# A change to a kernel

A Trainium2 kernel in raw Bass. Each change is traced through the code before it is run; then its result is given, and at the end why.

## The inputs

From the reference program:

~~~python
kernel_name = 'mk_decoder_postln_d1_seqx_r4_9c9e71'
~~~

The reference program's inputs, by name, type and shape:

~~~text
x: float32 [4, 512, 1024]
ctx_4096: float32 [4, 1601, 1024]
L0_attn_w_down: float32 [128, 1024]
L0_attn_b_down: float32 [128]
L0_attn_w_up: float32 [1024, 128]
L0_attn_b_up: float32 [1024]
L0_attn_gate1: float32 []
L0_attn_hy_in_w: float32 [552, 128]
L0_attn_hy_conv_w: float32 [288, 1, 7]
L0_attn_hy_conv_b: float32 [288]
L0_attn_hy_dt_bias: float32 [4]
L0_attn_hy_A_log: float32 [4]
L0_attn_hy_D: float32 [4]
L0_attn_hy_fcD_w: float32 [4, 256]
L0_attn_hy_norm_w: float32 [256]
L0_attn_hy_out_w: float32 [128, 256]
L0_xattn_Wq_d: float32 [1024, 128]
L0_xattn_W_qk: float32 [128, 1024]
L0_xattn_Wkv_d: float32 [1024, 64]
L0_xattn_Wv_u: float32 [64, 1024]
L0_ffn_gate_w: int32 [1024, 3584]
L0_ffn_gate_z: int32 [8, 3584]
L0_ffn_gate_s: float32 [8, 3584]
L0_ffn_up_w: int32 [1024, 3584]
L0_ffn_up_z: int32 [8, 3584]
L0_ffn_up_s: float32 [8, 3584]
L0_ffn_down_w: int32 [3584, 1024]
L0_ffn_down_z: int32 [28, 1024]
L0_ffn_down_s: float32 [28, 1024]
~~~

## The kernel

This version passes the check below. Parts that the changes do not touch are left out, as marked.

~~~python
import concourse.bass as bass
from concourse import mybir
from contextlib import ExitStack
F32 = mybir.dt.float32
F32R = mybir.dt.float32r
I32 = mybir.dt.int32
ALU = mybir.AluOpType
ACT = mybir.ActivationFunctionType
AX = mybir.AxisListType.X
P = 128
L, NB = 4, 512
TOK = L * NB
HID = 1024
KC = HID // P
QT = NB // P
NT = TOK // P
DM, DIN, DST, NH, HD, TAPS = 128, 256, 16, 4, 64, 7
CONV = DIN + 2 * DST
ZD = DIN + 2 * NH
RING = 4
def mixer(nc, d, x1):
    with ExitStack() as ctx:
        def sb(name, shape, dt=F32):
            return ctx.enter_context(nc.sbuf_tensor(name, shape, dt))
        def sem(name):
            return ctx.enter_context(nc.semaphore("a_" + name))
        T, V, S, G, Q = nc.tensor, nc.vector, nc.scalar, nc.gpsimd, nc.sync
# ... lines 28 to 33 left out
        s_x, s_xc, s_tr, s_xst, s_fcd = (sem(n) for n in ("x", "xc", "tr", "xst", "fcd"))
# ... lines 35 to 39 left out
        ident = sb("a_ident", [P, P])
# ... lines 41 to 82 left out
        ps = [ctx.enter_context(nc.psum_tensor(f"a_ps{k}", [P, 512], F32)) for k in range(8)]
# ... lines 84 to 89 left out
        MIXES = (3, 0, 1, 2)
        CHUNKS = [(l, b) for b in MIXES for l in reversed(range(L))]
        OUTS = (0, 1, 3, 2)
        def sync():
            for dst, src in ((wd, d["wd"]), (bd, d["bd"])):
                Q.dma_start(dst[:], src).then_inc(first, 16)
            for l in range(2):
                Q.dma_start(xt[:, l, :, :], d["xT"][:, :, l * NB:(l + 1) * NB]).then_inc(xin[l], 16)
            for dst, src in ((ident, d["ident"]), (wzd, d["wzd"]), (wx, d["wx"]), (cw, d["cw"].partition_broadcast(P)),
                             (cb, d["cb"]), (dtb, d["dtb"].partition_broadcast(P)),
                             (alog, d["alog"].partition_broadcast(P)), (dres, d["dres"].partition_broadcast(P)),
                             (fcd, d["fcd"]), (nw, d["nw"]), (wo, d["wo"]), (wup, d["wup"]),
                             (bup, d["bup"].partition_broadcast(P)), (g1, d["g1"].partition_broadcast(P))):
                Q.dma_start(dst[:], src).then_inc(small, 16)
            for l in range(2, L):
                Q.wait_ge(s_down, l - 1)
                Q.dma_start(xt[:, l % 2, :, :], d["xT"][:, :, l * NB:(l + 1) * NB]).then_inc(xin[l % 2], 16)
            Q.wait_ge(s_down, L)
            for t in range(NT):
                if t >= RING:
                    Q.wait_ge(s_out, t - RING + 1)
                Q.dma_start(xr[:, t % RING, :], d["x"][t * P:(t + 1) * P, :]).then_inc(xres[t % RING], 16)
            for r in range(RING):
                Q.wait_ge(stored[r], NT // RING * 16)
        def tensor():
# ... lines 115 to 124 left out
            def channels_first(i, k):
                l, b = CHUNKS[k]
                T.wait_ge(s_xc, i * NT + k + 1)
                if k >= 2:
                    T.wait_ge(s_xst, i * NT + k - 1)
                else:
                    T.wait_ge(s_dt, (i + 1) * NT)
                for c in range(2):
                    ins = T.transpose(ps[k % 2][:, c * P:(c + 1) * P], xc[:, l, b, c * P:(c + 1) * P], ident[:, :])
                ins.then_inc(s_tr, 1)
            def x_fcd(i, k):
                l, b = CHUNKS[k]
                t = l * QT + b
                T.wait_ge(s_xst, i * NT + k + 1)
                for c in range(2):
                    ins = T.matmul(ps[2][:, t * NH:(t + 1) * NH], xst[:, c, t * P:(t + 1) * P], fcd[:, c, :],
                                   start=(c == 0), stop=(c == 1))
                return ins
            for i in range(2):
                if i:
                    T.wait_ge(s_u, QT)
                for t in range(NT):
                    if t >= 4:
                        T.wait_ge(s_dt, i * NT + t - 3)
                    T.matmul(ps[t % 4][:, 0:ZD], u[:, t * P:(t + 1) * P], wzd[:, :], start=True, stop=True).then_inc(s_z, 1)
                for k, (l, b) in enumerate(CHUNKS):
                    t = l * QT + b
# ... lines 152 to 157 left out
                    T.matmul(px[:, 0:CONV], ones_r[:, :], cbh[:, :], start=False, stop=False)
                    T.matmul(px[:, 0:CONV], ones_r[:, :], cbl[:, :], start=False, stop=True).then_inc(s_x, 1)
                    if k >= 2:
                        channels_first(i, k - 2)
# ... lines 162 to 194 left out
        def scalar():
            S.wait_ge(first, 32)
            for l in range(L):
                S.wait_ge(s_down, l + 1)
                S.activation(u[:, l * NB:(l + 1) * NB], ps[l][:, :], ACT.Gelu, bias=bd[:, :]).then_inc(s_gelu, 1)
            S.wait_ge(small, 14 * 16)
            S.wait_ge(s_clamp, 1)
# ... lines 202 to 204 left out
            for i in range(2):
# ... lines 206 to 216 left out
                def channels_first(k):
                    l, b = CHUNKS[k]
                    t = l * QT + b
                    S.wait_ge(s_tr, i * NT + k + 1)
                    S.copy(xst[:, :, t * P:(t + 1) * P],
                           ps[k % 2][:, 0:2 * P].rearrange("p (c k) -> p c k", c=2)).then_inc(s_xst, 1)
# ... lines 223 to 229 left out
                def rms_norm(n):
                    b = OUTS[n]
                    if b == MIXES[0]:
                        S.wait_ge(s_yzg, i + 1)
                    else:
                        S.wait_ge(s_yz, i * 3 + MIXES.index(b))
                    for l in range(L):
                        ins = S.activation(sz[:, l, b, :], y[:, l, b, :], ACT.Square, accum_out=ss[:, b * L + l:b * L + l + 1])
                    ins.then_inc(s_sq, 1)
                    S.wait_ge(s_mean, i * QT + n + 1)
                    S.activation(rs[:, b * L:(b + 1) * L], rs[:, b * L:(b + 1) * L], ACT.Sqrt).then_inc(s_root, 1)
                def project_out(n):
                    b = OUTS[n]
                    if n == 0:
                        S.wait_ge(s_fcd, i + 1)
                    for z in range(2):
                        S.wait_ge(s_turn, i * 2 * QT + 2 * n + z + 1)
                        S.copy(xst_v[:, :, 2 * z:2 * z + 2, b, :],
                               ps[z][:, :].rearrange("p (c l k) -> p c l k", c=2, l=2)).then_inc(s_turned, 1)
                    S.wait_ge(s_proj, i * QT + n + 1)
                    S.copy(by_group(u[:, :])[:, :, b, :], ps[6 + n % 2][:, :].rearrange("p (l k) -> p l k", l=L)).then_inc(s_u, 1)
                rms_norm(0)
                project_out(0)
# ... lines 253 to 256 left out
            def std(t):
                S.wait_ge(s_var, t + 1)
                S.activation(rstd[:, t % RING:t % RING + 1], rstd[:, t % RING:t % RING + 1], ACT.Sqrt).then_inc(s_std, 1)
            def normalise(t):
                r = t % RING
                if t >= RING:
                    S.wait_ge(stored[r], 16 * (t // RING))
                S.wait_ge(s_nmr, t + 1)
                S.activation(xo[:, r, :], xr[:, r, :], ACT.Identity, bias=nmr[:, r:r + 1], scale=rstd[:, r:r + 1]).then_inc(s_out, 1)
                S.wait_ge(s_out, t + 1)
                S.dma_start(x1[t * P:(t + 1) * P, :], xo[:, r, :]).then_inc(stored[r], 16)
# ... lines 268 to 272 left out
        def vector():
            n = 0
            def own(ins):
                nonlocal n
                n += 1
                ins.then_inc(s_own, 1)
            for l in range(L):
                V.wait_ge(s_gelu, l + 1)
                V.tensor_copy(xmid[:, l * NB:(l + 1) * NB], u[:, l * NB:(l + 1) * NB]).then_inc(s_xmid, 1)
            V.memset(ones[:, :], 1.0).then_inc(s_ones, 1)
            V.wait_ge(small, 14 * 16)
# ... lines 284 to 372 left out
                def rms_norm(k):
                    b = OUTS[k]
                    r = slice(b * L, (b + 1) * L)
                    V.wait_ge(s_sq, i * QT + k + 1)
                    V.tensor_scalar(rs[:, r], ss[:, r], 1.0 / DIN, 1e-5, ALU.mult, ALU.add).then_inc(s_mean, 1)
                    V.wait_ge(s_root, i * QT + k + 1)
                    own(V.reciprocal(rs[:, r], rs[:, r]))
                    V.wait_ge(s_own, n)
                    V.tensor_tensor(y[:, :, b, :], y[:, :, b, :], rs[:, r].unsqueeze(2).broadcast_to([P, L, DIN]),
                                    ALU.mult).then_inc(s_normed, 1)
# ... lines 383 to 393 left out
            def project(t):
                nonlocal n
                r = t % RING
                V.wait_ge(s_bup, t + 1)
                V.wait_ge(s_up, t + 1)
                for k in range(2):
                    sl = slice(k * 512, (k + 1) * 512)
                    V.scalar_tensor_tensor(out=xr[:, r, sl], in0=xr[:, r, sl], scalar=2.0, in1=ps[2 * r + k][:, :],
                                           op0=ALU.mult, op1=ALU.add).then_inc(s_res, 1)
                for k in range(2):
                    V.wait_ge(s_res, 2 * t + k + 1)
                    own(V.bn_stats(stats[:, r, k, :], xr[:, r, k * 512:(k + 1) * 512]))
                V.wait_ge(s_own, n)
                if t >= RING:
                    V.wait_ge(s_out, t - RING + 1)
                own(V.bn_aggr(mv[:, r, :], stats[:, r, :, :].rearrange("p a b -> p (a b)")))
                V.wait_ge(s_own, n)
                V.tensor_scalar(rstd[:, r:r + 1], mv[:, r, 1:2], 1e-5, None, ALU.add).then_inc(s_var, 1)
            def normalise(t):
                r = t % RING
                V.wait_ge(s_std, t + 1)
                own(V.reciprocal(rstd[:, r:r + 1], rstd[:, r:r + 1]))
                V.wait_ge(s_own, n)
                V.scalar_tensor_tensor(out=nmr[:, r:r + 1], in0=mv[:, r, 0:1], scalar=-1.0, in1=rstd[:, r:r + 1],
                                       op0=ALU.mult, op1=ALU.mult).then_inc(s_nmr, 1)
# ... lines 419 to 423 left out
        def gpsimd():
            n = 0
            G.wait_ge(s_half, 1)
            for i in range(2):
# ... lines 428 to 431 left out
                for s in range(L):
                    xs = xc[:, s, b, 0:DIN].rearrange("p (h e) -> p h e", h=NH).unsqueeze(1).broadcast_to([P, L, NH, HD])
                    ws = mm[:, b, :, s, :].unsqueeze(3).broadcast_to([P, L, NH, HD])
                    dst = (y[:, :, b, :] if s == 0 else tmpg[:, :, :]).rearrange("p t (h e) -> p t h e", h=NH)
                    G.tensor_tensor(dst, xs, ws, ALU.mult).then_inc(s_pool, 1)
                    n += 1
# ... lines 438 to 452 left out
NKV = 1601
NKT = -(-NKV // P)
KPAD = NKT * P
HEADS, LAT = 16, 64
NKC = -(-NKV // 512)
KCHUNK = [min(512, NKV - 512 * n) for n in range(NKC)]
GROUPS = [4, 4, 4, 1]
TURNS = [g for s in (0, 2) for g in (*((s + z, 1, k) for z in (0, 1) for k in range(3)), (s, 2, 3))]
NTURN = len(TURNS)
UNITS = QT
NHEAD = L * HEADS
def attention(nc, d, x1, x2):
    with ExitStack() as ctx:
        def sb(name, shape, dt=F32):
            return ctx.enter_context(nc.sbuf_tensor(name, shape, dt))
        def sem(name):
            return ctx.enter_context(nc.semaphore("b_" + name))
        T, V, S, G, Q = nc.tensor, nc.vector, nc.scalar, nc.gpsimd, nc.sync
        small, later_in, xin, cin, stored = sem("small"), sem("later"), sem("xin"), [sem("cin0"), sem("cin1")], sem("stored")
        s_zero, s_y0 = sem("zero"), sem("y0")
        s_kv, s_kh, s_kl = sem("kv"), sem("kh"), sem("kl")
        s_xt, s_xa, s_xd, s_cqp, s_cq, s_cnp, s_cn = (sem(n) for n in ("xt", "xt_act", "xt_dve", "cq_ps", "cq", "cn_ps", "cn"))
        s_wq, s_q, s_qh, s_ql = sem("wq"), sem("q"), sem("qh"), sem("ql")
        s_sa, s_sb, s_ma, s_mb, s_nm, s_ex = (sem(n) for n in ("sa", "sb", "max_a", "max_b", "nm", "ex"))
        s_tr, s_ph, s_pl, s_pv, s_ot = (sem(n) for n in ("tr", "ph", "pl", "pv", "ot"))
        s_sm, s_rd, s_op, s_yo, s_ya = (sem(n) for n in ("sm", "rd", "out_ps", "yo", "ya"))
        s_own, s_var, s_std, s_norm = sem("vector_own"), sem("var"), sem("std"), sem("norm")
        ident = sb("b_ident", [P, P])
        wqd = sb("b_wqd", [P, KC, P])
        wkv = sb("b_wkv", [P, KC, P])
        wqk = sb("b_wqk", [P, HEADS, LAT])
        wqs = sb("b_wqs", [P, 2, 2, LAT])
        wv = sb("b_wv", [P, HEADS * LAT])
        cx = sb("b_cx", [P, 2, KC, 512])
        xn = sb("b_xn", [P, QT, HID])
        xT = sb("b_xT", [P, KC, NB])
        cq = sb("b_cq", [P, NB])
        y = sb("b_y", [P, QT, HID])
        kh = sb("b_kh", [P, KPAD], F32R)
        kl = sb("b_kl", [P, KPAD], F32R)
        cn = sb("b_cn", [P, NKT, P], F32R)
        qs = [sb(f"b_qs{j}", [P, NB], F32R) for j in range(2)]
        pr = [sb(f"b_pr{q}", [P, KPAD]) for q in range(UNITS)]
        pth = [sb(f"b_pth{j}", [P, NKT, 2 * P], F32R) for j in range(2)]
        ptl = [sb(f"b_ptl{j}", [P, NKT, 2 * P], F32R) for j in range(2)]
        ot = sb("b_ot", [P, NB])
        yo = sb("b_yo", [P, 2, QT, LAT])
        mx = sb("b_mx", [P, 2])
        nm = sb("b_nm", [P, 2])
        den = sb("b_den", [P, 2, QT, 2])
        rd = sb("b_rd", [P, 2, QT])
        stats = sb("b_stats", [P, QT, 2, 6])
        mv = sb("b_mv", [P, QT, 2])
        rstd = sb("b_rstd", [P, QT])
        sc = ctx.enter_context(nc.psum_tensor("b_sc", [P, 4 * 512], F32))
        tp = [ctx.enter_context(nc.psum_tensor(f"b_tp{k}", [P, 512], F32)) for k in range(3)]
        po = ctx.enter_context(nc.psum_tensor("b_po", [P, 512], F32))
        x1_v = x1.rearrange("(b q p) f -> b p q f", b=L, p=P)
        x2_v = x2.rearrange("(b q p) f -> b p q f", b=L, p=P)
        def turn_of(g, e):
            u, units, k = TURNS[e]
            return u, units, k, GROUPS[k], u // 2
        def sync():
            for dst, src in ((wkv, d["wkv"]), (ident, d["ident"])):
                Q.dma_start(dst[:], src).then_inc(small, 16)
            for b in range(L):
                for n in range(NKC):
                    if n == 2:
                        if b:
                            Q.wait_ge(s_y0, b)
                            Q.wait_ge(s_xt, b * KC)
                        Q.dma_start(xn[:, :, :], x1_v[b, :, :, :]).then_inc(xin, 16)
                    if b * NKC + n >= 2:
                        Q.wait_ge(s_kv, b * NKC + n - 1)
                    Q.dma_start(cx[:, n % 2, :, 0:KCHUNK[n]], d["ctxT"][b, :, :, n * 512:n * 512 + KCHUNK[n]]).then_inc(cin[n % 2], 16)
            Q.wait_ge(stored, 16 * L)
        def tensor():
            T.wait_ge(small, 32)
            def project(g):
                T.wait_ge(s_wq, g + 1)
                if g % HEADS:
                    T.wait_ge(s_pl, (g - 1) * NTURN + 1)
                T.matmul(tp[0][:, :], wqs[:, g % 2, :, :].rearrange("p a e -> p (a e)"), cq[:, :],
                         start=True, stop=True).then_inc(s_q, 1)
            def turn(g, e):
                u, units, k, ng, s = turn_of(g, e)
                T.wait_ge(s_ex, (g * UNITS + u + units) * 2)
                if k in (1, 2):
                    if u or g % HEADS:
                        T.wait_ge(s_pl, g * NTURN + e - (3 if e in (1, 2, 8, 9) else 2))
                elif k == 3:
                    T.wait_ge(s_pl, g * NTURN + e - 2)
                elif u == 1 or u == 3:
                    if u == 1 and g % HEADS < HEADS - 1:
                        T.wait_ge(s_ql, g + 2)
                    elif u == 1:
                        T.wait_ge(s_pl, g * NTURN + 1)
                    elif u == 3 and g % HEADS:
                        T.wait_ge(s_yo, g)
                    else:
                        T.wait_ge(s_pl, g * NTURN + 8)
                elif u == 2:
                    T.wait_ge(s_pl, g * NTURN + 7)
                elif g % HEADS:
                    T.wait_ge(s_pl, g * NTURN)
                else:
                    T.wait_ge(s_ql, g + 1)
                n = 0
                for z in range(units):
                    for c in range(4 * k, 4 * k + ng):
                        ins = T.transpose(tp[k % 3][:, n * P:(n + 1) * P], pr[u + z][:, c * P:(c + 1) * P], ident[:, :])
                        n += 1
                ins.then_inc(s_tr, 1)
            def weigh(g, s, part):
                if part == 0:
                    if g:
                        T.wait_ge(s_ot, g)
                    T.wait_ge(s_pl, g * NTURN + 7 * (s + 1))
                for n in range(part * NKT, (part + 1) * NKT):
                    t, src = n // 2, (pth, ptl)[n % 2]
                    ins = T.matmul(po[:, s * 256:(s + 1) * 256], cn[:, t, :], src[s][:, t, :],
                                   start=(n == 0), stop=(n == 2 * NKT - 1))
                if part == 1:
                    ins.then_inc(s_pv, 1)
            def output(g):
                T.wait_ge(s_ot, g + 1)
                if g % HEADS < HEADS - 1:
                    T.wait_ge(s_pl, (g + 1) * NTURN + 8)
                else:
                    T.wait_ge(s_pl, (g + 1) * NTURN)
                h = g % HEADS
                for q in range(QT):
                    ins = T.matmul(tp[0][:, q * LAT:(q + 1) * LAT], ot[:, q * P:(q + 1) * P],
                                   wv[:, h * LAT:(h + 1) * LAT], start=True, stop=True)
                ins.then_inc(s_op, 1)
            for b in range(L):
                if b:
                    T.wait_ge(s_yo, b * HEADS)
                for n in range(NKC):
                    w = KCHUNK[n]
                    T.wait_ge(cin[n % 2], 16 * (b * 2 + n // 2 + 1))
                    for c in range(KC):
                        ins = T.matmul(sc[:, n * 512:n * 512 + w], wkv[:, c, :], cx[:, n % 2, c, 0:w],
                                       start=(c == 0), stop=(c == KC - 1))
                    ins.then_inc(s_kv, 1)
                T.wait_ge(xin, 16 * (b + 1))
                for c in range(KC):
                    if c >= 2:
                        T.wait_ge(s_xd if c % 2 else s_xa, b * KC // 2 + c // 2)
                    for q in range(QT):
                        ins = T.transpose(tp[c % 2][:, q * P:(q + 1) * P], xn[:, q, c * P:(c + 1) * P], ident[:, :])
                    ins.then_inc(s_xt, 1)
                T.wait_ge(later_in, 48)
                T.wait_ge(s_xa, (b + 1) * KC // 2)
                T.wait_ge(s_xd, (b + 1) * KC // 2)
                for c in range(KC):
                    ins = T.matmul(po[:, :], wqd[:, c, :], xT[:, c, :], start=(c == 0), stop=(c == KC - 1))
                ins.then_inc(s_cqp, 1)
                for k in range(len(GROUPS)):
                    T.wait_ge(s_kl, b * NKC + k + 1)
                    if k == 0:
                        T.wait_ge(s_zero, 1)
                    if k >= 2:
                        T.wait_ge(s_cn, b * 4 + k - 1)
                    for t in range(4 * k, 4 * k + GROUPS[k]):
                        for z, src in enumerate((kh, kl)):
                            ins = T.transpose(tp[k % 2][:, (t - 4 * k) * P + z * LAT:(t - 4 * k) * P + (z + 1) * LAT],
                                              src[0:LAT, t * P:(t + 1) * P].bitcast(F32), ident[0:LAT, 0:LAT])
                    ins.then_inc(s_cnp, 1)
                T.wait_ge(s_cq, b + 1)
                T.wait_ge(s_cn, (b + 1) * 4)
                g0 = b * HEADS
                project(g0)
                for g in range(g0, g0 + HEADS):
                    for q in range(UNITS):
                        u = g * UNITS + q
                        if q == 0:
                            T.wait_ge(s_ql, g + 1)
                        for half in range(2):
                            if u:
                                T.wait_ge(s_ex, 2 * u - 1 + half)
                            for n in (2 * half, 2 * half + 1):
                                w = KCHUNK[n] + KCHUNK[n] % 2
                                for z, k in enumerate((kh, kl)):
                                    ins = T.matmul(sc[:, n * 512:n * 512 + w], qs[g % 2][:, q * P:(q + 1) * P],
                                                   k[:, n * 512:n * 512 + w], start=(z == 0), stop=(z == 1))
                            ins.then_inc(s_sb if half else s_sa, 1)
                        first = g == g0
                        if q:
                            for k in range(3):
                                turn(g, TURNS.index((q - 1, 1, k)))
                        elif not first:
                            for k in range(3):
                                turn(g - 1, TURNS.index((UNITS - 1, 1, k)))
                        if q == 3:
                            weigh(g, 0, 0)
                        elif not first:
                            weigh(g - 1, *((0, 1), (1, 0), (1, 1))[q])
                        if q == 0 and not first:
                            turn(g - 1, NTURN - 1)
                        if q == 1 and g < g0 + HEADS - 1:
                            project(g + 1)
                        if q == 2:
                            turn(g, NTURN // 2 - 1)
                        if q == 3 and not first:
                            output(g - 1)
                for e in range(TURNS.index((UNITS - 1, 1, 0)), NTURN):
                    turn(g, e)
                weigh(g, 0, 1)
                weigh(g, 1, 0)
                weigh(g, 1, 1)
                output(g)
        def scalar():
            for dst, src in ((wqd, d["wqd"]), (wqk, d["wqk"]), (wv, d["wv"])):
                S.dma_start(dst[:], src).then_inc(later_in, 16)
            def project(g):
                S.wait_ge(s_q, g + 1)
                S.copy(qs[g % 2][:, :], tp[0][:, :]).then_inc(s_qh, 1)
            def turn(g, e):
                u, units, k, ng, s = turn_of(g, e)
                S.wait_ge(s_tr, g * NTURN + e + 1)
                if e % 7 == 0 and g:
                    S.wait_ge(s_pv, 2 * (g - 1) + s + 1)
                if units == 2:
                    S.copy(pth[s][:, 4 * k, 0:2 * P], tp[k % 3][:, 0:2 * P]).then_inc(s_ph, 1)
                else:
                    lo = (u % 2) * P
                    S.copy(pth[s][:, 4 * k:4 * k + ng, lo:lo + P],
                           tp[k % 3][:, 0:ng * P].rearrange("p (t e) -> p t e", e=P)).then_inc(s_ph, 1)
            def output(g):
                S.wait_ge(s_pv, 2 * (g + 1))
                if g:
                    S.wait_ge(s_op, g)
                S.copy(ot[:, :], po[:, :]).then_inc(s_ot, 1)
            for b in range(L):
                if b == 0:
                    S.wait_ge(small, 32)
                for n in range(NKC):
                    S.wait_ge(s_kv, b * NKC + n + 1)
                    S.copy(kh[:, n * 512:n * 512 + KCHUNK[n]], sc[:, n * 512:n * 512 + KCHUNK[n]]).then_inc(s_kh, 1)
                for c in range(0, KC, 2):
                    S.wait_ge(s_xt, b * KC + c + 1)
                    S.copy(xT[:, c, :], tp[0][:, :]).then_inc(s_xa, 1)
                S.wait_ge(s_cqp, b + 1)
                S.copy(cq[:, :], po[:, :]).then_inc(s_cq, 1)
                g0 = b * HEADS
                project(g0)
                for g in range(g0, g0 + HEADS):
                    first = g == g0
                    for q in range(UNITS):
                        u = g * UNITS + q
                        if q:
                            for k in range(3):
                                turn(g, TURNS.index((q - 1, 1, k)))
                        elif not first:
                            for k in range(3):
                                turn(g - 1, TURNS.index((UNITS - 1, 1, k)))
                        if q == 0 and g >= 2:
                            S.wait_ge(s_rd, g - 1)
                        if g and q < 2:
                            S.wait_ge(s_tr, (g - 1) * NTURN + 7)
                        elif g:
                            S.wait_ge(s_tr, g * NTURN)
                        if u == 0:
                            S.wait_ge(s_zero, 1)
                        S.wait_ge(s_nm, u + 1)
                        for half, (lo, hi) in enumerate(((0, 1024), (1024, NKV))):
                            S.activation(pr[q][:, lo:hi], sc[:, lo:hi], ACT.Exp, bias=nm[:, q % 2:q % 2 + 1],
                                         scale=0.125, accum_out=den[:, g % 2, q, half:half + 1]).then_inc(s_ex, 1)
                        if q == 0 and not first:
                            turn(g - 1, NTURN - 1)
                        if q == 1 and g < g0 + HEADS - 1:
                            project(g + 1)
                        if q == 2:
                            turn(g, NTURN // 2 - 1)
                            if not first:
                                output(g - 1)
                for e in range(TURNS.index((UNITS - 1, 1, 0)), NTURN):
                    turn(g, e)
                output(g)
                S.wait_ge(s_var, b + 1)
                S.activation(rstd[:, :], rstd[:, :], ACT.Sqrt).then_inc(s_std, 1)
                S.wait_ge(s_norm, b + 1)
                S.dma_start(x2_v[b, :, :, :], y[:, :, :]).then_inc(stored, 16)
        def vector():
            own = 0
            for t in (kh, kl, *pr):
                ins = V.memset(t[:, NKV:KPAD].bitcast(F32) if t.dtype == F32R else t[:, NKV:KPAD], 0.0)
            ins.then_inc(s_zero, 1)
            def project(g):
                V.wait_ge(s_qh, g + 1)
                V.tensor_tensor(qs[g % 2][LAT:P, :], tp[0][LAT:P, :], qs[g % 2][LAT:P, :].bitcast(F32),
                                ALU.subtract).then_inc(s_ql, 1)
            def turn(g, e):
                u, units, k, ng, s = turn_of(g, e)
                V.wait_ge(s_ph, g * NTURN + e + 1)
                if units == 2:
                    V.tensor_tensor(ptl[s][:, 4 * k, 0:2 * P], tp[k % 3][:, 0:2 * P], pth[s][:, 4 * k, 0:2 * P].bitcast(F32),
                                    ALU.subtract).then_inc(s_pl, 1)
                else:
                    lo = (u % 2) * P
                    V.tensor_tensor(ptl[s][:, 4 * k:4 * k + ng, lo:lo + P],
                                    tp[k % 3][:, 0:ng * P].rearrange("p (t e) -> p t e", e=P),
                                    pth[s][:, 4 * k:4 * k + ng, lo:lo + P].bitcast(F32), ALU.subtract).then_inc(s_pl, 1)
            def sums(g):
                V.wait_ge(s_ex, (g + 1) * UNITS * 2)
                V.tensor_tensor(rd[:, g % 2, :], den[:, g % 2, :, 0], den[:, g % 2, :, 1], ALU.add).then_inc(s_sm, 1)
                V.wait_ge(s_sm, g + 1)
                V.reciprocal(rd[:, g % 2, :], rd[:, g % 2, :]).then_inc(s_rd, 1)
            def output(g):
                V.wait_ge(s_op, g + 1)
                V.wait_ge(s_rd, g + 1)
                if g >= 2:
                    V.wait_ge(s_ya, g - 1)
                V.tensor_tensor(yo[:, g % 2, :, :], tp[0][:, 0:QT * LAT].rearrange("p (q e) -> p q e", q=QT),
                                rd[:, g % 2, :].unsqueeze(2).broadcast_to([P, QT, LAT]), ALU.mult).then_inc(s_yo, 1)
            for b in range(L):
                for n in range(NKC):
                    sl = slice(n * 512, n * 512 + KCHUNK[n])
                    V.wait_ge(s_kh, b * NKC + n + 1)
                    V.tensor_tensor(kl[:, sl], sc[:, sl], kh[:, sl].bitcast(F32), ALU.subtract).then_inc(s_kl, 1)
                for c in range(1, KC, 2):
                    V.wait_ge(s_xt, b * KC + c + 1)
                    V.tensor_copy(xT[:, c, :], tp[1][:, :]).then_inc(s_xd, 1)
                for k in range(len(GROUPS)):
                    V.wait_ge(s_cnp, b * 4 + k + 1)
                    V.tensor_copy(cn[:, 4 * k:4 * k + GROUPS[k], :],
                                  tp[k % 2][:, 0:GROUPS[k] * P].rearrange("p (t e) -> p t e", e=P)).then_inc(s_cn, 1)
                g0 = b * HEADS
                project(g0)
                for g in range(g0, g0 + HEADS):
                    first = g == g0
                    for q in range(UNITS):
                        u = g * UNITS + q
                        if u:
                            V.wait_ge(s_nm, u)
                        V.wait_ge(s_sa, u + 1)
                        V.tensor_reduce(mx[:, 0:1], sc[:, 0:1024], AX, ALU.max).then_inc(s_ma, 1)
                        V.wait_ge(s_sb, u + 1)
                        V.tensor_reduce(mx[:, 1:2], sc[:, 1024:NKV], AX, ALU.max).then_inc(s_mb, 1)
                        if u >= 2:
                            V.wait_ge(s_ex, 2 * (u - 1))
                        V.wait_ge(s_mb, u + 1)
                        V.tensor_scalar(nm[:, q % 2:q % 2 + 1], mx[:, 0:1], mx[:, 1:2], -0.125, ALU.max, ALU.mult).then_inc(s_nm, 1)
                        if q:
                            for k in range(3):
                                turn(g, TURNS.index((q - 1, 1, k)))
                        elif not first:
                            for k in range(3):
                                turn(g - 1, TURNS.index((UNITS - 1, 1, k)))
                        if q == 0 and not first:
                            turn(g - 1, NTURN - 1)
                            sums(g - 1)
                        if q == 1 and g < g0 + HEADS - 1:
                            project(g + 1)
                        if q == 2:
                            turn(g, NTURN // 2 - 1)
                        if q == 3 and not first:
                            output(g - 1)
# ... lines 812 to 814 left out
                output(g)
                V.wait_ge(s_ya, g + 1)
                for q in range(QT):
                    for c in range(2):
# ... lines 819 to 835 left out
        def gpsimd():
            G.wait_ge(later_in, 48)
            def project(g):
                if g >= 2:
                    G.wait_ge(s_q, g - 1)
                G.tensor_copy(wqs[:, g % 2, :, :], wqk[:, g % HEADS:g % HEADS + 1, :].broadcast_to([P, 2, LAT])).then_inc(s_wq, 1)
            def output(g):
                h = g % HEADS
                G.wait_ge(s_yo, g + 1)
                if g:
                    G.wait_ge(s_ya, g)
                yh = y[:, :, h * LAT:(h + 1) * LAT]
                G.tensor_tensor(yh, yh, yo[:, g % 2, :, :], ALU.add).then_inc(s_ya, 1)
            for b in range(L):
                G.wait_ge(xin, 16 * (b + 1))
# ... lines 851 to 868 left out
INTER = 3584
NI = INTER // P
HALF = TOK // 2
HT = HALF // P
NB2 = HALF // 512
XR = 4
ORDER = "u0 u1 g0 g1 u2 g2 u3 g3 g4 d0 d1 g5 g6 u4 d2 u5 d3 d4 u6 g7 d5 d6 d7 u7".split()
PLACE = {x: k % 4 for k, x in enumerate(ORDER)}
POOLED = "u1 u3 g4 g5 g6 u5 u6 u7".split()
RAW = ("gw", "gz", "uw", "uz", "dw", "dz")
def ffn(nc, d, x2, y_out):
    with ExitStack() as ctx:
        def sb(name, shape, dt=F32):
            return ctx.enter_context(nc.sbuf_tensor(name, shape, dt))
        def sem(name):
            return ctx.enter_context(nc.semaphore("c_" + name))
        T, V, S, G, Q = nc.tensor, nc.vector, nc.scalar, nc.gpsimd, nc.sync
# ... lines 886 to 895 left out
        ident = sb("c_ident", [P, P])
# ... lines 897 to 915 left out
        pair = [ctx.enter_context(nc.psum_tensor(f"c_ps{k}", [P, HALF], F32)) for k in range(4)]
        x2_v = x2.rearrange("(f t p) n -> f t p n", f=2, p=P)
        out_v = y_out.rearrange("(f t p) n -> f t p n", f=2, p=P)
        def steps(j):
            if j == 0:
                return [x for x in ORDER if x[0] != "d"]
            if j == NI:
                return [x for x in ORDER if x[0] == "d"]
            return ORDER
        def pooled_by(j, x):
            return V if POOLED.index(x) % 2 == 0 and j == 0 else G
        def scaled_before(t, q):
            return t * len(POOLED) + q + 1
        def added(eng, t, x):
            n, k = x[0], int(x[1])
            if n == "d":
                eng.wait_ge(s_a[n], t * KC + k + 1)
            elif k:
                eng.wait_ge(s_a[n], t * (KC - 1) + k)
            else:
                eng.wait_ge(s_0[n], t + 1)
        def sync():
            Q.dma_start(ident[:, :], d["ident"]).then_inc(small, 16)
            Q.dma_start(sd[:, :, :], d["sd"]).then_inc(small, 16)
            Q.dma_start(sgu[:, :, :], d["gus"]).then_inc(small, 16)
            def load(f, j):
                t = f * NI + j
                for n in RAW:
                    if t:
                        Q.wait_ge(s_sub[n[0]], t)
                    src = d[n][j, :, :] if n[1] == "w" else d[n][j:j + 1, :].broadcast_to([P, HID])
                    Q.dma_start(raw[n][:, :], src).then_inc(s_raw[n], 16)
            for f in range(2):
                for t in range(HT):
                    if t >= XR:
                        Q.wait_ge(s_turn, 2 * (f * HT + t - XR + 1))
                    elif f:
                        Q.wait_ge(stored[t % XR], 16 * (HT // XR))
                    Q.dma_start(xs[:, t % XR, :], x2_v[f, t]).then_inc(xin[t % XR], 16)
                    if t == HT - 1:
                        load(f, 0)
                load(f, 1)
                for j in range(2, NI):
                    load(f, j)
                for t in range(HT):
                    Q.wait_ge(s_out, f * HT + t + 1)
                    Q.dma_start(out_v[f, t], xs[:, t % XR, :]).then_inc(stored[t % XR], 16)
            for r in range(XR):
                Q.wait_ge(stored[r], 16 * 2 * (HT // XR))
        def tensor():
            T.wait_ge(small, 48)
            def product(f, j, x):
# ... lines 968 to 978 left out
                if same:
                    at, z = same[-1]
                    if z in POOLED:
                        T.wait_ge(s_c, (f * NI + at) * len(POOLED) + POOLED.index(z) + 1)
                    else:
                        added(T, f * NI + at - (z[0] == "d"), z)
# ... lines 985 to 1013 left out
        def scalar():
            S.wait_ge(small, 48)
            def product(f, j, x):
# ... lines 1017 to 1022 left out
                if k == 0:
                    S.wait_ge(s_sc, t + 1)
                    if t >= 2:
                        S.wait_ge(s_silu if n == "g" else s_h, t - 1)
                    S.wait_ge(s_p[n], t * KC + 1)
                    S.activation(part[n][t % 2][:, :], ps[:, :], ACT.Identity, scale=column).then_inc(s_0[n], 1)
# ... lines 1029 to 1035 left out
            def silu(f, j):
                t = f * NI + j
                if t:
                    S.wait_ge(s_h, t)
                added(S, t, "g7")
                S.activation(sg[:, :], part["g"][t % 2][:, :], ACT.Silu).then_inc(s_silu, 1)
            def high(f, j):
                t = f * NI + j
                if t:
                    S.wait_ge(s_p["d"], t * KC)
                S.wait_ge(s_h, t + 1)
                S.copy(hh[:, :], h[:, :]).then_inc(s_hh, 1)
            for f in range(2):
                for k in range(2 * HT):
# ... lines 1050 to 1072 left out
        def vector():
            own = 0
            V.wait_ge(small, 48)
            def subtract_zeros(f, j, n):
                t = f * NI + j
                if t >= 2:
                    V.wait_ge(s_p[n], (t - 1) * KC)
                V.wait_ge(s_raw[n + "z"], 16 * (t + 1))
                V.wait_ge(s_raw[n + "w"], 16 * (t + 1))
                V.tensor_tensor(w[n][t % 2][:, :], raw[n + "w"][:, :], raw[n + "z"][:, :], ALU.subtract).then_inc(s_sub[n], 1)
            def scales(f, j):
                t = f * NI + j
                if t >= 2:
                    for n in "gu":
                        V.wait_ge(s_a[n], (t - 1) * (KC - 1))
                V.tensor_copy(scol[:, t % 2, :], sgu[:, :, j]).then_inc(s_sc, 1)
            def product(f, j, x):
# ... lines 1090 to 1100 left out
                if x in POOLED:
                    if pooled_by(j, x) is V:
                        added(V, t, f"{n}{k - 1}")
                        V.wait_ge(s_c, scaled_before(t, POOLED.index(x)))
                        V.tensor_tensor(total, total, scaled[POOLED.index(x) % 2][:, :], ALU.add).then_inc(s_a[n], 1)
                elif k:
                    column = scol[:, t % 2, "gu".index(n) * KC + k:"gu".index(n) * KC + k + 1]
# ... lines 1108 to 1111 left out
            def hidden(f, j):
                t = f * NI + j
                if t:
                    V.wait_ge(s_hl, t)
                    V.wait_ge(s_hh, t)
                V.wait_ge(s_silu, t + 1)
                added(V, t, "u7")
                V.tensor_tensor(h[:, :], sg[:, :], part["u"][t % 2][:, :], ALU.mult).then_inc(s_h, 1)
            for f in range(2):
                for k in range(2 * HT):
# ... lines 1122 to 1124 left out
                    V.tensor_tensor(xl[at], pair[k % 4][:, 0:512].rearrange("p (c k) -> p c k", c=4),
                                    xh[at].bitcast(F32), ALU.subtract).then_inc(s_xl, 1)
                    if g and t % 2:
                        V.wait_ge(s_xl, f * 2 * HT + k + 1)
# ... lines 1129 to 1175 left out
        def gpsimd():
            def product(f, j, x):
                n, k = x[0], int(x[1])
                if x not in POOLED or pooled_by(j, x) is V:
                    return
                t = f * NI + j
                total = part[n][t % 2][:, :]
                added(G, t, f"{n}{k - 1}")
                G.wait_ge(s_c, scaled_before(t, POOLED.index(x)))
                G.tensor_tensor(total, total, scaled[POOLED.index(x) % 2][:, :], ALU.add).then_inc(s_a[n], 1)
            def low(f, j):
                t = f * NI + j
                if t:
                    G.wait_ge(s_p["d"], t * KC)
                G.wait_ge(s_hh, t + 1)
                G.tensor_tensor(hl[:, :], h[:, :], hh[:, :].bitcast(F32), ALU.subtract).then_inc(s_hl, 1)
            for f in range(2):
                for t in range(0, HT, 2):
# ... lines 1194 to 1208 left out
def network(nc, d, out):
    x1 = nc.dram_tensor("x1", [TOK, HID], F32).ap()
    x2 = nc.dram_tensor("x2", [TOK, HID], F32).ap()
    mixer(nc, {k[2:]: v for k, v in d.items() if k[:2] == "a_"}, x1)
    attention(nc, {k[2:]: v for k, v in d.items() if k[:2] == "b_"}, x1, x2)
    ffn(nc, {k[2:]: v for k, v in d.items() if k[:2] == "c_"}, x2, out)
# ... lines 1215 to 1247 left out
def kernel(**inputs):
# ... lines 1249 to 1252 left out
    for name, a in layouts(inputs).items():
        arrays[f"in_{name}"] = a
        d[name] = nc.dram_tensor(f"in_{name}", a.shape, mybir.dt.from_np(a.dtype), kind="ExternalInput").ap()
    for k in "abc":
        d[f"{k}_ident"] = d["ident"]
    out = nc.dram_tensor("out_0_dram", (TOK, HID), F32, kind="ExternalOutput").ap()
# ... lines 1259 to 1262 left out
~~~

## The check

Each version is built for the chip and then run in the instruction-level simulator with its race detector on. The run must end, and the outputs must be finite and agree with the reference within bounds. A version can fail by a data race, a semaphore race, a deadlock, NaN or inf, wrong values, a read of memory that it has not written, or a refusal by the build. The simulator fills memory that was never written with NaN and refuses most reads of bytes that still belong to an earlier tile.

## Change 1, to the kernel above

~~~diff
--- before.py
+++ after.py
@@ -459,6 +459,8 @@
 GROUPS = [4, 4, 4, 1]
 TURNS = [g for s in (0, 2) for g in (*((s + z, 1, k) for z in (0, 1) for k in range(3)), (s, 2, 3))]
 NTURN = len(TURNS)
+BY_ACT = [e for e in range(NTURN) if TURNS[e][2] in (0, 3)]
+BY_DVE = [e for e in range(NTURN) if TURNS[e][2] in (1, 2)]
 UNITS = QT
 NHEAD = L * HEADS
 def attention(nc, d, x1, x2):
@@ -470,12 +472,12 @@
         T, V, S, G, Q = nc.tensor, nc.vector, nc.scalar, nc.gpsimd, nc.sync
         small, later_in, xin, cin, stored = sem("small"), sem("later"), sem("xin"), [sem("cin0"), sem("cin1")], sem("stored")
         s_zero, s_y0 = sem("zero"), sem("y0")
-        s_kv, s_kh, s_kl = sem("kv"), sem("kh"), sem("kl")
+        s_kv, s_kh, s_kf, s_kl = sem("kv"), sem("kh"), sem("kf"), sem("kl")
         s_xt, s_xa, s_xd, s_cqp, s_cq, s_cnp, s_cn = (sem(n) for n in ("xt", "xt_act", "xt_dve", "cq_ps", "cq", "cn_ps", "cn"))
         s_wq, s_q, s_qh, s_ql = sem("wq"), sem("q"), sem("qh"), sem("ql")
         s_sa, s_sb, s_ma, s_mb, s_nm, s_ex = (sem(n) for n in ("sa", "sb", "max_a", "max_b", "nm", "ex"))
-        s_tr, s_ph, s_pl, s_pv, s_ot = (sem(n) for n in ("tr", "ph", "pl", "pv", "ot"))
-        s_sm, s_rd, s_op, s_yo, s_ya = (sem(n) for n in ("sm", "rd", "out_ps", "yo", "ya"))
+        s_tr, s_pa, s_pd, s_pv, s_ot = (sem(n) for n in ("tr", "p_act", "p_dve", "pv", "ot"))
+        s_sm, s_rd, s_oe, s_op, s_yo, s_ya = (sem(n) for n in ("sm", "rd", "out_even", "out_ps", "yo", "ya"))
         s_own, s_var, s_std, s_norm = sem("vector_own"), sem("var"), sem("std"), sem("norm")
         ident = sb("b_ident", [P, P])
         wqd = sb("b_wqd", [P, KC, P])
@@ -490,12 +492,12 @@
         y = sb("b_y", [P, QT, HID])
         kh = sb("b_kh", [P, KPAD], F32R)
         kl = sb("b_kl", [P, KPAD], F32R)
-        cn = sb("b_cn", [P, NKT, P], F32R)
+        cn = sb("b_cn", [P, NKT, LAT])
         qs = [sb(f"b_qs{j}", [P, NB], F32R) for j in range(2)]
         pr = [sb(f"b_pr{q}", [P, KPAD]) for q in range(UNITS)]
-        pth = [sb(f"b_pth{j}", [P, NKT, 2 * P], F32R) for j in range(2)]
-        ptl = [sb(f"b_ptl{j}", [P, NKT, 2 * P], F32R) for j in range(2)]
-        ot = sb("b_ot", [P, NB])
+        pt = [sb(f"b_pt{j}", [P, NKT, 2 * P]) for j in range(2)]
+        kf = sb("b_kf", [LAT, KPAD])
+        ot = sb("b_ot", [P, 2 * P])
         yo = sb("b_yo", [P, 2, QT, LAT])
         mx = sb("b_mx", [P, 2])
         nm = sb("b_nm", [P, 2])
@@ -512,6 +514,11 @@
         def turn_of(g, e):
             u, units, k = TURNS[e]
             return u, units, k, GROUPS[k], u // 2
+        def copied(eng, g, e):
+            if e in BY_ACT:
+                eng.wait_ge(s_pa, g * len(BY_ACT) + BY_ACT.index(e) + 1)
+            else:
+                eng.wait_ge(s_pd, g * len(BY_DVE) + BY_DVE.index(e) + 1)
         def sync():
             for dst, src in ((wkv, d["wkv"]), (ident, d["ident"])):
                 Q.dma_start(dst[:], src).then_inc(small, 16)
@@ -531,30 +538,32 @@
             def project(g):
                 T.wait_ge(s_wq, g + 1)
                 if g % HEADS:
-                    T.wait_ge(s_pl, (g - 1) * NTURN + 1)
+                    copied(T, g - 1, 0)
                 T.matmul(tp[0][:, :], wqs[:, g % 2, :, :].rearrange("p a e -> p (a e)"), cq[:, :],
                          start=True, stop=True).then_inc(s_q, 1)
             def turn(g, e):
                 u, units, k, ng, s = turn_of(g, e)
                 T.wait_ge(s_ex, (g * UNITS + u + units) * 2)
                 if k in (1, 2):
-                    if u or g % HEADS:
-                        T.wait_ge(s_pl, g * NTURN + e - (3 if e in (1, 2, 8, 9) else 2))
+                    if u:
+                        copied(T, g, e - (4 if u == 2 else 3))
+                    elif g % HEADS:
+                        copied(T, g - 1, e + 10)
                 elif k == 3:
-                    T.wait_ge(s_pl, g * NTURN + e - 2)
+                    copied(T, g, e - 3)
                 elif u == 1 or u == 3:
                     if u == 1 and g % HEADS < HEADS - 1:
                         T.wait_ge(s_ql, g + 2)
                     elif u == 1:
-                        T.wait_ge(s_pl, g * NTURN + 1)
+                        copied(T, g, 0)
                     elif u == 3 and g % HEADS:
                         T.wait_ge(s_yo, g)
                     else:
-                        T.wait_ge(s_pl, g * NTURN + 8)
+                        copied(T, g, 7)
                 elif u == 2:
-                    T.wait_ge(s_pl, g * NTURN + 7)
+                    copied(T, g, 6)
                 elif g % HEADS:
-                    T.wait_ge(s_pl, g * NTURN)
+                    copied(T, g - 1, 13)
                 else:
                     T.wait_ge(s_ql, g + 1)
                 n = 0
@@ -567,24 +576,29 @@
                 if part == 0:
                     if g:
                         T.wait_ge(s_ot, g)
-                    T.wait_ge(s_pl, g * NTURN + 7 * (s + 1))
+                    copied(T, g, 7 * s + 6)
+                    copied(T, g, 7 * s + 5)
                 for n in range(part * NKT, (part + 1) * NKT):
-                    t, src = n // 2, (pth, ptl)[n % 2]
-                    ins = T.matmul(po[:, s * 256:(s + 1) * 256], cn[:, t, :], src[s][:, t, :],
-                                   start=(n == 0), stop=(n == 2 * NKT - 1))
+                    t, z = n // 2, n % 2
+                    ins = T.matmul(po[z * LAT:(z + 1) * LAT, s * P:(s + 1) * P], cn[:, t, :], pt[s][:, t, z * P:(z + 1) * P],
+                                   start=(t == 0), stop=(t == NKT - 1))
                 if part == 1:
                     ins.then_inc(s_pv, 1)
             def output(g):
                 T.wait_ge(s_ot, g + 1)
                 if g % HEADS < HEADS - 1:
-                    T.wait_ge(s_pl, (g + 1) * NTURN + 8)
+                    copied(T, g + 1, 7)
                 else:
-                    T.wait_ge(s_pl, (g + 1) * NTURN)
+                    copied(T, g, 13)
                 h = g % HEADS
-                for q in range(QT):
-                    ins = T.matmul(tp[0][:, q * LAT:(q + 1) * LAT], ot[:, q * P:(q + 1) * P],
-                                   wv[:, h * LAT:(h + 1) * LAT], start=True, stop=True)
-                ins.then_inc(s_op, 1)
+                for z in range(2):
+                    if z:
+                        T.wait_ge(s_oe, g + 1)
+                    for s in range(2):
+                        q = 2 * s + z
+                        ins = T.matmul(tp[0][:, q * LAT:(q + 1) * LAT], ot[z * LAT:(z + 1) * LAT, s * P:(s + 1) * P],
+                                       wv[z * LAT:(z + 1) * LAT, h * LAT:(h + 1) * LAT], start=True, stop=True)
+                    ins.then_inc(s_op if z else s_oe, 1)
             for b in range(L):
                 if b:
                     T.wait_ge(s_yo, b * HEADS)
@@ -609,18 +623,18 @@
                     ins = T.matmul(po[:, :], wqd[:, c, :], xT[:, c, :], start=(c == 0), stop=(c == KC - 1))
                 ins.then_inc(s_cqp, 1)
                 for k in range(len(GROUPS)):
-                    T.wait_ge(s_kl, b * NKC + k + 1)
+                    T.wait_ge(s_kf, b * NKC + k + 1)
                     if k == 0:
                         T.wait_ge(s_zero, 1)
                     if k >= 2:
                         T.wait_ge(s_cn, b * 4 + k - 1)
                     for t in range(4 * k, 4 * k + GROUPS[k]):
-                        for z, src in enumerate((kh, kl)):
-                            ins = T.transpose(tp[k % 2][:, (t - 4 * k) * P + z * LAT:(t - 4 * k) * P + (z + 1) * LAT],
-                                              src[0:LAT, t * P:(t + 1) * P].bitcast(F32), ident[0:LAT, 0:LAT])
+                        ins = T.transpose(tp[k % 2][:, (t - 4 * k) * LAT:(t - 4 * k + 1) * LAT],
+                                          kf[:, t * P:(t + 1) * P], ident[0:LAT, 0:LAT])
                     ins.then_inc(s_cnp, 1)
                 T.wait_ge(s_cq, b + 1)
                 T.wait_ge(s_cn, (b + 1) * 4)
+                T.wait_ge(s_kl, (b + 1) * NKC)
                 g0 = b * HEADS
                 project(g0)
                 for g in range(g0, g0 + HEADS):
@@ -670,25 +684,28 @@
                 S.copy(qs[g % 2][:, :], tp[0][:, :]).then_inc(s_qh, 1)
             def turn(g, e):
                 u, units, k, ng, s = turn_of(g, e)
+                if e not in BY_ACT:
+                    return
                 S.wait_ge(s_tr, g * NTURN + e + 1)
                 if e % 7 == 0 and g:
                     S.wait_ge(s_pv, 2 * (g - 1) + s + 1)
                 if units == 2:
-                    S.copy(pth[s][:, 4 * k, 0:2 * P], tp[k % 3][:, 0:2 * P]).then_inc(s_ph, 1)
+                    S.copy(pt[s][:, 4 * k, 0:2 * P], tp[k % 3][:, 0:2 * P]).then_inc(s_pa, 1)
                 else:
                     lo = (u % 2) * P
-                    S.copy(pth[s][:, 4 * k:4 * k + ng, lo:lo + P],
-                           tp[k % 3][:, 0:ng * P].rearrange("p (t e) -> p t e", e=P)).then_inc(s_ph, 1)
+                    S.copy(pt[s][:, 4 * k:4 * k + ng, lo:lo + P],
+                           tp[k % 3][:, 0:ng * P].rearrange("p (t e) -> p t e", e=P)).then_inc(s_pa, 1)
             def output(g):
                 S.wait_ge(s_pv, 2 * (g + 1))
                 if g:
                     S.wait_ge(s_op, g)
-                S.copy(ot[:, :], po[:, :]).then_inc(s_ot, 1)
+                S.copy(ot[:, :], po[:, 0:2 * P]).then_inc(s_ot, 1)
             for b in range(L):
                 if b == 0:
                     S.wait_ge(small, 32)
                 for n in range(NKC):
                     S.wait_ge(s_kv, b * NKC + n + 1)
+                    S.copy(kf[:, n * 512:n * 512 + KCHUNK[n]], sc[0:LAT, n * 512:n * 512 + KCHUNK[n]]).then_inc(s_kf, 1)
                     S.copy(kh[:, n * 512:n * 512 + KCHUNK[n]], sc[:, n * 512:n * 512 + KCHUNK[n]]).then_inc(s_kh, 1)
                 for c in range(0, KC, 2):
                     S.wait_ge(s_xt, b * KC + c + 1)
@@ -736,7 +753,7 @@
                 S.dma_start(x2_v[b, :, :, :], y[:, :, :]).then_inc(stored, 16)
         def vector():
             own = 0
-            for t in (kh, kl, *pr):
+            for t in (kh, kl, kf, *pr):
                 ins = V.memset(t[:, NKV:KPAD].bitcast(F32) if t.dtype == F32R else t[:, NKV:KPAD], 0.0)
             ins.then_inc(s_zero, 1)
             def project(g):
@@ -745,15 +762,14 @@
                                 ALU.subtract).then_inc(s_ql, 1)
             def turn(g, e):
                 u, units, k, ng, s = turn_of(g, e)
-                V.wait_ge(s_ph, g * NTURN + e + 1)
-                if units == 2:
-                    V.tensor_tensor(ptl[s][:, 4 * k, 0:2 * P], tp[k % 3][:, 0:2 * P], pth[s][:, 4 * k, 0:2 * P].bitcast(F32),
-                                    ALU.subtract).then_inc(s_pl, 1)
-                else:
-                    lo = (u % 2) * P
-                    V.tensor_tensor(ptl[s][:, 4 * k:4 * k + ng, lo:lo + P],
-                                    tp[k % 3][:, 0:ng * P].rearrange("p (t e) -> p t e", e=P),
-                                    pth[s][:, 4 * k:4 * k + ng, lo:lo + P].bitcast(F32), ALU.subtract).then_inc(s_pl, 1)
+                if e not in BY_DVE:
+                    return
+                V.wait_ge(s_tr, g * NTURN + e + 1)
+                if e % 7 == 1 and g:
+                    V.wait_ge(s_pv, 2 * (g - 1) + s + 1)
+                lo = (u % 2) * P
+                V.tensor_copy(pt[s][:, 4 * k:4 * k + ng, lo:lo + P],
+                              tp[k % 3][:, 0:ng * P].rearrange("p (t e) -> p t e", e=P)).then_inc(s_pd, 1)
             def sums(g):
                 V.wait_ge(s_ex, (g + 1) * UNITS * 2)
                 V.tensor_tensor(rd[:, g % 2, :], den[:, g % 2, :, 0], den[:, g % 2, :, 1], ALU.add).then_inc(s_sm, 1)
@@ -777,7 +793,7 @@
                 for k in range(len(GROUPS)):
                     V.wait_ge(s_cnp, b * 4 + k + 1)
                     V.tensor_copy(cn[:, 4 * k:4 * k + GROUPS[k], :],
-                                  tp[k % 2][:, 0:GROUPS[k] * P].rearrange("p (t e) -> p t e", e=P)).then_inc(s_cn, 1)
+                                  tp[k % 2][:, 0:GROUPS[k] * LAT].rearrange("p (t e) -> p t e", e=LAT)).then_inc(s_cn, 1)
                 g0 = b * HEADS
                 project(g0)
                 for g in range(g0, g0 + HEADS):
~~~

### Trace

**Step 1. Hunks in order.**
- `BY_ACT` and `BY_DVE` split the 14 turns by k.
- Semaphores: `s_kf`, `s_pa`, `s_pd`, `s_oe` are new; `s_ph`, `s_pl` are gone.
- Buffers: `cn` becomes fp32 [128, 13, 64]; `pth`/`ptl` become fp32 `pt`; `kf` [64, 1664] is new; `ot` shrinks to 256 columns.
- `copied` maps a turn to its engine's count.
- Tensor `project`, `turn`: waits rewritten over `tp[0..2]`.
- `weigh`: two partition halves of `po`. `output`: two row halves of `ot` and `wv` into `tp[0]`.
- The `cn` transposes read `kf`; the `s_kl` wait moves later.
- Scalar and vector: each copies its own turns; `kf` is filled and its pad zeroed; the `cn` copy has width 64.

**Step 2. Turn numbering.** `TURNS` gives e0-2 = unit 0 with k 0,1,2; e3-5 = unit 1; e6 = (0,2,3); e7-9 = unit 2; e10-12 = unit 3; e13 = (2,2,3). So `BY_ACT` = [0,3,6,7,10,13] and `BY_DVE` = [1,2,4,5,8,9,11,12]. The loops visit e in rising order: 0-2 at q=1, 3-6 at q=2, 7-9 at q=3, 10-13 at the next q=0. Per head `s_pa` gains 6 and `s_pd` gains 8, matching `g * len(...) + index + 1`. Each has one incrementing engine.

**Step 3. Is every `tp` bank free before its next write?**
- tp1 and tp2: e4→1, e5→2 (minus 3); e8→4, e9→5 (minus 4 for u==2); e11→8, e12→9. For unit 0 of a later head, e1→(g-1,11), e2→(g-1,12). Each is the last user of that bank.
- First head of a batch, e1: tp1 was last used by `cn` groups 1 and 3, covered by `s_cn >= (b+1)*4`. For e2, tp2 was last read at (g-1, 12), which `weigh(g-1,1,0)` awaited.
- tp0 in order: e0, project(g+1), e3, e6, e7, output(g-1), e10, e13. project waits `copied(T, g-1, 0)` in its own numbering, that is turn 0 of the current head. e3 waits `s_ql >= g+2`, or turn 0 on the last head, where no project ran. e6 waits 3, e7 waits 6, output waits (g+1,7) in its own numbering, e10 waits `s_yo >= g`, e13 waits 10, next e0 waits 13. On the first head e10 waits 7, as no output came between.

ACT reads only tp0 among turns and DVE only tp1 and tp2, so the split adds no ACT/DVE bank collision. The chain has no gap.

**Step 4. Can `pt` be overwritten while `weigh` reads it?** Both engines write `pt[s]`. ACT waits at e%7==0 and DVE at e%7==1 for `s_pv >= 2*(g-1)+s+1`. For g=1, s=0 that is 1, from `weigh(0,0,1)` at q=0 of head 1, before e1. For s=1 it is 2, from `weigh(0,1,1)` at q=2, before e7 and e8. Later turns of that half follow on the same engine. The new DVE wait closes what `s_ph` used to cover.

**Step 5. Is all of `pt` written before `weigh`?** Part 0 waits `copied` for 7s+6 (ACT's last) and 7s+5 (DVE's last). Columns t=0..11 come from k=0..2 and t=12 from the two-unit turn. Part 1 follows on the same queue. All 13 by 256 columns are covered.

**Step 6. Accumulation bits in `po`.** n runs 0..25, t = n//2, z = n%2. Part 0 ends with t=6,z=0; part 1 starts with t=6,z=1. Starts fall at n=0 and n=1, in the same bank with both groups open. Does the second start clear the first group? The Trainium skill's PSUM page states that clearing is per bank and written 32-partition quadrants; z=0 writes quadrants 0-1 and z=1 quadrants 2-3, so the groups are independent. The s=1 starts clear bits over the s=0 columns, yet the s=0 sums ended in `weigh(g,0,1)`, and data stays. These are column tiles over all 128 rows, so the row-tile hazard is not raised here. `s_pv` sits on n=25, and matmuls complete in program order.

**Step 7. Row tiles in `output`.** z=0 contracts partitions 0-63, z=1 partitions 64-127, both into the tp0 bank. Different row tiles in one bank may collide, as the Trainium skill's PSUM page says. Between them stands `T.wait_ge(s_oe, g + 1)`, with `s_oe` raised by the second z=0 matmul. It rises once per head, so g+1 is exact. The `s_op` increment sits on the last z=1 matmul. Before z=0 the earlier tp0 writers have been read out; after z=1 the next writer waits `s_yo`. Properly guarded.

**Step 8. Values.** `pt[s]` holds unit 2s+z at columns z*128. `po[z*64.., s*128..]` is therefore the latent sum for q=2s+z, `ot` copies all 256 written columns, and `output` stores at q*64. `wv` rows 64-127 must repeat rows 0-63. The layouts are left out, but the old code multiplied stacked high and low latent rows of `ot` by all 128 `wv` rows in one contraction, which only made sense with duplicated weights. The old `cn` took rows 0:64 of `kh` and `kl`, whose sum is `sc[0:64]`, exactly what `kf` copies. fp32 replaces the high/low pair, so precision is not an evident loss.

**Step 9. `kf` coverage and reuse.** ACT writes columns 0..1600 by chunk, and the memset writes 1601..1663 before `s_zero`, awaited at k==0. Group 3 reads 1536..1663, chunk 3 plus pad. Each group k waits `s_kf >= b*4+k+1`. On the next batch, ACT waits `s_kv`, raised by matmuls issued after the old transposes. Transposes put out [128, 64] with K=64 and a 64 by 64 identity; four fill 256 columns, matching the DVE copy's `GROUPS[k] * LAT`.

**Step 10. The moved `s_kl` wait.** Scores overwrite `sc` and read `kl`; `T.wait_ge(s_kl, (b + 1) * NKC)` precedes project(g0). ACT reads a bank for `kf` then `kh`, and DVE reads it only after `s_kh`, so no shared bank access appears.

**Step 11. Deadlock.** `weigh(g-1,1,0)` at q=1 needs turns 12 and 13, transposed at q=0 and copied by DVE and ACT at their q=0. Output(g-1) at q=3 needs turn 7, copied by ACT before its exp. ACT's output(g-1) at q=2 needs `s_op >= g-1`, from q=3 of the head before. At the batch end T runs turns 10-13, three weighs, output; ACT matches. The vector tail is left out (lines 812 to 814) and is not judged.

**Step 12. Operands and space.** fp32 `cn` (M=64) against fp32 `pt` (N=128) into partition 64 is a legal column tile; `ot` and `wv` halves share start partition 64. `pt` removes 26,624 bytes per partition, against 6,656 added by `kf`, so space shrinks.

**Step 13. Forecast.** No fault was found. The riskiest access is the z=1 row-tile write into tp0, closed by `T.wait_ge(s_oe, g + 1)`; next is DVE's direct write of `pt`, closed by its `s_pv` wait. The remaining doubt lies in the left-out layouts and vector tail. The version is expected to pass.

Verdict before the run: it passes the check (chance of passing: 88 in 100).

### Result

The version passed the check. It also gave the right result on a Trainium2 chip.

## Why change 1 passed

A near version failed with a data race:

~~~text
PsumBankConflict: PSUM bank conflict (core 0): PE WRITE(b_tp0) and the earlier PE WRITE(b_tp0) both use PSUM bank 4, partitions 0-31, and nothing orders them: the earlier instruction is PE instruction #756 and engine PE is only synchronized with PE instructions through #734. PSUM collision: two Tensor Engine matmuls from different row tiles (stationary operands at SBUF partitions 0 and 64, tiling mode 64x128) write the same PSUM bank quadrant (partitions 0-127 and 0-127) without ordering. The PE array runs different row tiles of one tiling mode concurrently; on trn2 this is NRT error 1004 (PSUM_COLLISION) at 4 or more fp32 columns per matmul and silently wrong sums at 1-2 columns.
[cut]
~~~

From that version to this one:

~~~diff
--- before.py
+++ after.py
@@ -478,5 +478,5 @@
         s_sa, s_sb, s_ma, s_mb, s_nm, s_ex = (sem(n) for n in ("sa", "sb", "max_a", "max_b", "nm", "ex"))
         s_tr, s_pa, s_pd, s_pv, s_ot = (sem(n) for n in ("tr", "p_act", "p_dve", "pv", "ot"))
-        s_sm, s_rd, s_op, s_yo, s_ya = (sem(n) for n in ("sm", "rd", "out_ps", "yo", "ya"))
+        s_sm, s_rd, s_oe, s_op, s_yo, s_ya = (sem(n) for n in ("sm", "rd", "out_even", "out_ps", "yo", "ya"))
         s_own, s_var, s_std, s_norm = sem("vector_own"), sem("var"), sem("std"), sem("norm")
         ident = sb("b_ident", [P, P])
@@ -592,9 +592,12 @@
                     copied(T, g, 13)
                 h = g % HEADS
-                for q in range(QT):
-                    s, z = q // 2, q % 2
-                    ins = T.matmul(tp[0][:, q * LAT:(q + 1) * LAT], ot[z * LAT:(z + 1) * LAT, s * P:(s + 1) * P],
-                                   wv[z * LAT:(z + 1) * LAT, h * LAT:(h + 1) * LAT], start=True, stop=True)
-                ins.then_inc(s_op, 1)
+                for z in range(2):
+                    if z:
+                        T.wait_ge(s_oe, g + 1)
+                    for s in range(2):
+                        q = 2 * s + z
+                        ins = T.matmul(tp[0][:, q * LAT:(q + 1) * LAT], ot[z * LAT:(z + 1) * LAT, s * P:(s + 1) * P],
+                                       wv[z * LAT:(z + 1) * LAT, h * LAT:(h + 1) * LAT], start=True, stop=True)
+                    ins.then_inc(s_op if z else s_oe, 1)
             for b in range(L):
                 if b:
~~~

The riskiest place is `output(g)` on the Tensor engine. The change splits `ot` and `wv` into partition halves, so the z=0 matmuls contract from SBUF partition 0 and the z=1 matmuls from partition 64. Both write all 128 partitions of `tp[0]`, which is one bank.

The PSUM page states that two Tensor writes from different row tiles of one tiling mode into one bank and quadrant must be ordered by software, and the message states the same rule. `T.wait_ge(s_oe, g + 1)` orders them here: `s_oe` rises once per head, on the second z=0 matmul, before the first z=1 matmul may start.

The near version looped `for q in range(QT)` with `z = q % 2`, so the row tiles alternated with no wait between them and only one increment on `s_op`. Its message names exactly this: two PE writes of `b_tp0` in bank 4, with stationary operands at partitions 0 and 64 and tiling mode 64x128. Which two of the four q collided is not printed. The unchanged kernel contracted all 128 rows of `ot`, so no second row tile existed.

`weigh` also splits the array, but into column tiles: its halves write `po` partitions 0-63 and 64-127, in different quadrants, so each `start` clears only its own half's bits.

The trace in hindsight. The forecast was right. Step 7 decided it: it named the row-tile hazard in the `tp[0]` bank and the `s_oe` wait that orders it, with the right count of g+1. The recounts hold: 6 and 8 copies per head, the minus 3 and minus 4 predecessors, `s_pv` values 1 and 2 for head 1, 26,624 bytes removed against 6,656 added by `kf`. Step 8 rested on left-out layouts for the repeated `wv` rows, and step 11 left the vector tail unjudged; the simulator pass and the chip's right result settle both for this version.

To carry over. When a matmul's contraction is split into operands at SBUF partitions 0 and 64 that write the same PSUM bank and quadrants in one tiling mode, check for a wait or an explicit drain that orders the first row tile's last matmul before the other row tile's first; a split of the output partitions into separate quadrants does not raise that hazard.
